# A change to a kernel

A Trainium2 kernel in raw Bass. Each change is traced through the code before it is run; then its result is given, and at the end why.

## The inputs

The reference program's inputs, by name, type and shape:

~~~text
L0_attn_hidden_states: float32 [1, 2048, 256]
L0_attn_q_w: float32 [256, 256]
L0_attn_q_b: float32 [256]
L0_attn_k_w: float32 [256, 256]
L0_attn_k_b: float32 [256]
L0_attn_v_w: float32 [256, 256]
L0_attn_v_b: float32 [256]
L0_attn_o_w: float32 [256, 256]
L0_attn_o_b: float32 [256]
L0_ffn_w_gate: float32 [256, 1024]
L0_ffn_w_up: float32 [256, 1024]
L0_ffn_w_down: float32 [1024, 256]
L1_attn_Wq: float32 [256, 2048]
L1_attn_bq: float32 [2048]
L1_attn_Wk: float32 [256, 2048]
L1_attn_bk: float32 [2048]
L1_attn_Wv: float32 [256, 2048]
L1_attn_bv: float32 [2048]
L1_attn_Wo: float32 [2048, 256]
L1_attn_bo: float32 [256]
L1_ffn_Wg: float32 [16, 256]
L1_ffn_W1: float32 [16, 176, 256]
L1_ffn_W3: float32 [16, 176, 256]
L1_ffn_W2: float32 [16, 256, 176]
L1_ffn_Ws1: float32 [352, 256]
L1_ffn_Ws3: float32 [352, 256]
L1_ffn_Ws2: float32 [256, 352]
~~~

## The kernel

This version passes the check below. Parts that the changes do not touch are left out, as marked.

~~~python
from contextlib import ExitStack
import concourse.bass as bass
from concourse import mybir
F32 = mybir.dt.float32
FR = mybir.dt.float32r
BF16 = mybir.dt.bfloat16
ALU = mybir.AluOpType
ACT = mybir.ActivationFunctionType
AX = mybir.AxisListType
P = 128
T = 2048
D = 256
KT = D // P
NT = T // P
CH = 512
NCH = T // CH
TC = CH // P
# ... lines 18 to 27 left out
NH = 16
HD = 128
QC = NH
SCALE = float(1.0 / (HD ** 0.5))
NEG = -1.0e30
FROM = 1
# ... lines 34 to 42 left out
SEMS = {
    "a": ("xn_rdy xT_ps xh_rdy xl_rdy q_ps kv_ps qs_rdy kvs_rdy vh_rdy vl_rdy rel_rdy mn_rdy ex_rdy "
          "f_rdy f_hi f_lo kva_ps kva_add gu_ps th_rdy s_rdy h_rdy ab_rdy win_rdy cnt_rdy hm_rdy "
# ... lines 46 to 52 stand in the diff
def build(nc, d, out):
    with ExitStack() as top:
        def sem(name):
            return top.enter_context(nc.semaphore(name))
        def sbuf(stack, name, shape, dt):
            return stack.enter_context(nc.sbuf_tensor(name, shape, dt))
        sems = {f"{k}_{s}": sem(f"{k}_{s}") for k, names in SEMS.items() for s in names}
        acc = sbuf(top, "acc", [P, NT, D], F32)
# ... lines 61 to 63 left out
        cb = sbuf(top, "cb", [P, NT, E + 1], F32)
        ps = top.enter_context(nc.psum_tensor("ps", [P, 8, CH], F32))
        mv = sbuf(top, "mv", [P, NT, 2], F32)
        rstd = sbuf(top, "rstd", [P, NT], F32)
# ... lines 68 to 72 left out
        with nc.Block() as block:
            @block.sync
            def _(sp):
                sp.dma_start(out[0].rearrange("(t p) d -> p t d", p=P), acc[:]).then_inc(stored, 16)
                sp.wait_ge(stored, 16)
def layer0(nc, top, d, acc, xTh, xTl, ident, ps, mv, rstd, sem, sems, sbuf):
    with ExitStack() as st:
# ... lines 80 to 92 left out
        with ExitStack() as s0:
            stg = sbuf(s0, "stg", [P, 2, STG], F32)
            bst = sbuf(s0, "bst", [P, NT, 6], F32)
            with nc.Block() as block:
                @block.sync
                def _(sp):
                    for h in range(4):
                        sp.dma_start(acc[:, 4 * h:4 * h + 4, :],
                                     d["x"][0, h * CH:(h + 1) * CH].rearrange("(t p) d -> p t d", p=P)).then_inc(x_in, 16)
                    for k in range(W0_COLS // STG):
                        if k >= 2:
                            sp.wait_ge(w_hi, k - 1)
                            sp.wait_ge(w_lo, k - 1)
                        sp.dma_start(stg[:, k % 2, :], d["w0"][:, k * STG:(k + 1) * STG]).then_inc(w_in[k % 2], 16)
                    sp.dma_start(ident[:], d["ident"]).then_inc(c_in, 16)
                    sp.dma_start(bd[:], d["bd"]).then_inc(c_in, 16)
                    sp.dma_start(bqc[:], d["bq0"]).then_inc(c_in, 16)
                    sp.dma_start(bkv[:], d["bkv0"].partition_broadcast(P)).then_inc(c_in, 16)
                    sp.dma_start(bo[:], d["bo0"].partition_broadcast(P)).then_inc(c_in, 16)
                    sp.wait_ge(c_in, 80)
# ... lines 113 to 120 left out
                def _(act):
                    act.wait_ge(sd_done, 1)
                    nc.scalar.activation(rstd[:], rstd[:], ACT.Sqrt).then_inc(sd_done, 1)
                    for k in range(W0_COLS // STG):
                        act.wait_ge(w_in[k % 2], 16 * (k // 2 + 1))
                        nc.scalar.activation(wh[:, k * STG:(k + 1) * STG], stg[:, k % 2, :], ACT.Copy).then_inc(w_hi, 1)
                @block.vector
                def _(dve):
                    dve.wait_ge(x_in, 64)
                    with dve.Fori(0, NT) as i:
                        nc.vector.bn_stats(bst[:, bass.ds(i, 1), :], acc[:, bass.ds(i, 1), :]).then_inc(st_done, 1)
                    dve.wait_ge(st_done, NT)
                    for i in range(NT):
                        nc.vector.bn_aggr(mv[:, i, :], bst[:, i, :]).then_inc(ag_done, 1)
                    dve.wait_ge(ag_done, NT)
                    nc.vector.tensor_scalar(rstd[:], mv[:, :, 1], 1e-5, None, ALU.add).then_inc(sd_done, 1)
                    dve.wait_ge(sd_done, 2)
                    nc.vector.reciprocal(rstd[:], rstd[:]).then_inc(rs_done, 1)
                    for k in range(W0_COLS // STG):
                        dve.wait_ge(w_hi, k + 1)
                        nc.vector.tensor_tensor(wl[:, k * STG:(k + 1) * STG], stg[:, k % 2, :],
                                                wh[:, k * STG:(k + 1) * STG].bitcast(F32), ALU.subtract).then_inc(w_lo, 1)
# ... lines 143 to 145 left out
def layer0_chunks(nc, d, acc, qfh, qfl, ident, ps, mv, rstd, wh, wl, bqc, bkv, kvacc, vh, vl, sems, sbuf):
    with ExitStack() as st:
# ... lines 148 to 150 left out
        qs = xn[:].rearrange("p t d -> p (t d)").rearrange("p (a b) -> p a b", a=KT)
# ... lines 152 to 178 left out
        with nc.Block() as block:
            @block.tensor
            def _(pe):
                with pe.Fori(0, NCH) as n:
# ... lines 183 to 209 left out
                    def gate_up(i):
                        bank = 2 + 2 * (i % 3)
# ... lines 212 to 260 left out
            def _(act):
                with act.Fori(0, NCH) as n:
# ... lines 263 to 278 left out
                    for s in range(2):
                        act.wait_ge(f_rdy, FROM + n * 2 + s + 1)
                        f, hi, lo = feature(s, n)
# ... lines 282 to 299 left out
            def _(pool):
                with pool.Fori(0, NCH) as n:
                    for s in range(2):
# ... lines 303 to 305 left out
                        f, hi, lo = feature(s, n)
# ... lines 307 to 309 left out
            def _(dve):
                with dve.Fori(0, NCH) as n:
# ... lines 312 to 338 left out
                    for i in range(NI0):
                        s = i // 4
                        u = n * NI0 + i
                        bank = 2 + 2 * (i % 3)
# ... lines 343 to 382 left out
def layer0_out(nc, acc, qfh, qfl, ps, mv, rstd, wh, wl, bo, bd, kvacc, sems, sbuf):
    with ExitStack() as st:
# ... lines 385 to 388 left out
        at = sbuf(st, "at", [P, KT, CH], F32)
# ... lines 390 to 394 left out
        with nc.Block() as block:
# ... lines 396 to 436 left out
            def _(dve):
# ... lines 438 to 464 left out
                dve.wait_ge(ag_rdy, FROM + NT)
                nc.vector.tensor_scalar(rstd[:], mv[:, :, 1], 1e-5, None, ALU.add).then_inc(sd, 1)
                dve.wait_ge(sd, FROM + 2)
                nc.vector.reciprocal(rstd[:], rstd[:]).then_inc(sd, 1)
def route(nc, d, acc, xTh, xTl, ident, cb, ps, mv, rstd, sem, sems, sbuf):
    G = 4
    with ExitStack() as st:
# ... lines 472 to 491 left out
        with nc.Block() as block:
            @block.sync
            def _(sp):
                sp.dma_start(wg[:], d["wg"]).then_inc(wg_in, 16)
                sp.dma_start(tie[:].rearrange("p a b -> p (a b)"), d["tie"].partition_broadcast(P)).then_inc(wg_in, 16)
                sp.dma_start(bo[:], d["bo1"].partition_broadcast(P)).then_inc(wg_in, 16)
# ... lines 498 to 519 left out
            def _(act):
                act.wait_ge(wg_in, FROM + 48)
                nc.scalar.activation(wgh[:], wg[:], ACT.Copy).then_inc(wg_hi, 1)
                with act.Fori(0, NCH) as n:
                    act.wait_ge(lg_ps, FROM + n)
                    act.wait_ge(xs_hi, FROM + n)
                    for kt in range(KT):
                        act.wait_ge(xT_ps, FROM + n * KT + kt + 1)
                        nc.scalar.activation(xch[:, kt, :], ps[:, kt, :], ACT.Copy).then_inc(xc_hi, 1)
# ... lines 529 to 531 left out
            def _(pool):
                pool.memset(cb[:, :, E:E + 1], 1.0)
                pool.wait_ge(wg_in, FROM + 48)
                with pool.Fori(0, NCH) as n:
                    pool.wait_ge(xn_rdy, FROM + n * TC + TC)
                    a = acc[:, bass.ds(n * TC, TC), :]
                    nc.gpsimd.tensor_tensor(a, a, bo[:].unsqueeze(1).broadcast_to([P, TC, D]), ALU.add).then_inc(bo_add, 1)
            @block.vector
            def _(dve):
                dve.wait_ge(wg_hi, FROM + 1)
                nc.vector.tensor_tensor(wgl[:], wg[:], wgh[:].bitcast(F32), ALU.subtract).then_inc(wg_lo, 1)
                with dve.Fori(0, NCH) as n:
                    dve.wait_ge(xT_ps, FROM + n * KT)
                    for j in range(TC):
                        t = n * TC + j
                        nc.vector.tensor_scalar(xn[:, j, :], acc[:, bass.ds(t, 1), :].rearrange("p a b -> p (a b)"),
                                                mv[:, bass.ds(t, 1), 0:1].rearrange("p a b -> p (a b)"), rstd[:, bass.ds(t, 1)],
                                                ALU.subtract, ALU.mult).then_inc(xn_rdy, 1)
                    dve.wait_ge(xs_lo, FROM + n)
                    for kt in range(KT):
                        dve.wait_ge(xc_hi, FROM + n * KT + kt + 1)
                        nc.vector.tensor_tensor(xcl[:, kt, :], ps[:, kt, :], xch[:, kt, :].bitcast(F32), ALU.subtract).then_inc(xc_lo, 1)
                    dve.wait_ge(xc_lo, FROM + n * KT + KT)
                    nc.vector.tensor_copy(xTl[:, :, bass.ds(n * CH, CH)], xcl[:].bitcast(F32)).then_inc(xs_lo, 1)
                    nc.vector.tensor_copy(xTh[:, :, bass.ds(n * CH, CH)], xch[:].bitcast(F32)).then_inc(xs_hi, 1)
# ... lines 557 to 563 left out
                    nc.vector.tensor_tensor(ex[:], lg, m1[:].unsqueeze(2).broadcast_to([P, TC, E]), ALU.subtract).then_inc(mx_rdy, 1)
                    dve.wait_ge(ex_rdy, FROM + n + 1)
                    step(2, nc.vector.tensor_reduce(m1[:], ex[:], AX.X, ALU.add))
                    step(3, nc.vector.reciprocal(m1[:], m1[:]))
                    step(4, nc.vector.tensor_tensor(sc[:], ex[:], m1[:].unsqueeze(2).broadcast_to([P, TC, E]), ALU.mult))
                    step(5, nc.vector.tensor_reduce(gm[:], sc[:].rearrange("p t (g e) -> p t g e", g=G), AX.X, ALU.max))
                    row = gm[:].unsqueeze(3).broadcast_to([P, TC, G, G])
                    col = gm[:].unsqueeze(2).broadcast_to([P, TC, G, G])
# ... lines 572 to 574 left out
                    step(7, nc.vector.tensor_tensor(c1, c1, tie[:, 0:G, 0:G].unsqueeze(1).broadcast_to([P, TC, G, G]), ALU.mult))
                    dve.wait_ge(c_rdy, FROM + 2 * n + 1)
                    step(8, nc.vector.tensor_tensor(c0, c0, c1, ALU.add))
                    step(9, nc.vector.tensor_reduce(keep[:], c0, AX.X, ALU.add))
                    step(10, nc.vector.tensor_scalar(keep[:], keep[:], 2.0, None, ALU.is_lt))
                    kb = keep[:].unsqueeze(3).broadcast_to([P, TC, G, E // G])
                    step(11, nc.vector.tensor_tensor(mk[:].rearrange("p t (g e) -> p t g e", g=G),
                                                     sc[:].rearrange("p t (g e) -> p t g e", g=G), kb, ALU.mult))
                    step(12, nc.vector.scalar_tensor_tensor(
                        mk[:].rearrange("p t (g e) -> p (t g) e", g=G), kb.rearrange("p t g e -> p (t g) e"), -1.0,
                        mk[:].rearrange("p t (g e) -> p (t g) e", g=G), ALU.add, ALU.add))
                    row = mk[:].unsqueeze(3).broadcast_to([P, TC, E, E])
                    col = mk[:].unsqueeze(2).broadcast_to([P, TC, E, E])
# ... lines 588 to 590 left out
                    step(14, nc.vector.tensor_tensor(e1, e1, tie[:].unsqueeze(1).broadcast_to([P, TC, E, E]), ALU.mult))
                    dve.wait_ge(c_rdy, FROM + 2 * n + 2)
                    step(15, nc.vector.tensor_tensor(e0, e0, e1, ALU.add))
                    step(16, nc.vector.tensor_reduce(rk[:], e0, AX.X, ALU.add))
                    nc.vector.scalar_tensor_tensor(cb[:, bass.ds(n * TC, TC), 0:E], rk[:], 4.0, sc[:], ALU.is_lt, ALU.mult)
def attention(nc, d, acc, xTh, xTl, ident, ps, sem, sems, sbuf):
    NP = (T * NH) // (NH * P)
    TILE = [NP - 1 - p for p in range(NP)]
    CK = [-(-(t + 1) // TC) for t in TILE]
# ... lines 600 to 602 left out
    NC, NPR = cumc[NP], cump[NP]
    TWO = sum(p == 2 for p in PR)
# ... lines 605 to 629 stand in the diff
        qs = sbuf(st, "qs", [P, T], F32)
        qTh = sbuf(st, "qTh", [P, T], FR)
        qTl = sbuf(st, "qTl", [P, T], FR)
        pr = sbuf(st, "pr", [P, 2, T], F32)
        pth = sbuf(st, "pth", [P, NT, 2, P], FR)
# ... lines 635 to 641 stand in the diff
        bh = sbuf(st, "bh", [P, 1], F32)
        cz = sbuf(st, "cz", [P, P], F32)
# ... lines 644 to 646 left out
        nb = sbuf(st, "nb", [P, 2], F32)
        rs = sbuf(st, "rs", [P, 2, 2], F32)
# ... lines 649 to 655 stand in the diff
            return min(CH, (TILE[p] + 1) * P - c * CH)
        def pair(p, q):
# ... lines 658 to 675 left out
        with nc.Block() as block:
            @block.sync
            def _(sp):
                sp.dma_start(kst[:], d["wkv1"][:, 0, :]).then_inc(k_in, 16)
                for k in range(KT):
                    sp.dma_start(pr[:, k, :], d["wq"][:, k * T:(k + 1) * T]).then_inc(wq_in, 16)
                sp.dma_start(bq[:], d["bq1"]).then_inc(b_in, 16)
                sp.dma_start(bk[:], d["bk1"]).then_inc(b_in, 16)
                sp.dma_start(cz[:], d["causal"]).then_inc(b_in, 16)
# ... lines 685 to 691 stand in the diff
                    sp.wait_ge(wo_lo, FROM + h)
                    sp.dma_start(ost[:], d["wo1"][:, bass.ds(h, 1), :].rearrange("p a b -> p (a b)")).then_inc(o_in, 16)
            @block.tensor
            def _(pe):
                def unit(k, g):
# ... lines 697 to 728 stand in the diff
                    i = TILE[p]
                    last = c == CK[p] - 1
                    for k, (a, b) in enumerate(PARTS):
                        m = nc.tensor.matmul(ps[:, c, 0:w], qT[a][:, i * P:(i + 1) * P], kT[b][:, c * CH:c * CH + w],
                                             start=k == 0, stop=k == 2 and not last)
                    if last:
                        m = nc.tensor.matmul(ps[:, c, w - P:w], idb[:], czb[:], start=False, stop=True)
                    if c % 2 == 0:
                        m.then_inc(s_ps, 1)
                def turn(p, k, h):
# ... lines 739 to 746 stand in the diff
                        m = nc.tensor.transpose(ps[:, 4 + n % 2, j * P:(j + 1) * P], pr[:, p % 2, t * P:(t + 1) * P], ident[:])
                    m.then_inc(T_ps, 1)
                def pv(m, k, h):
                    A = 2 * (m % NPA)
                    c = chunks(A)[k]
# ... lines 752 to 758 stand in the diff
                        n = 2 * P if t <= TILE[A + 1] else P
                        for e, (s, w) in enumerate(PARTS):
                            q = nc.tensor.matmul(ps[:, 6, 0:n], v2[:, t, s, :], pt[w][:, t, :, :].rearrange("p a b -> p (a b)")[:, 0:n],
                                                 start=k == 0 and j == 0 and e == 0,
                                                 stop=c == 0 and j == group(A, c) - 1 and e == 2, skip_group_check=True)
                    q.then_inc(pv_ps, 1)
                def project(m, h):
                    if m == 0:
                        pe.wait_ge(wo_hi, FROM + h + 1)
                        pe.wait_ge(wo_lo, FROM + h + 1)
# ... lines 769 to 774 left out
                def tile_scores(b, h):
                    for c in chunks(b):
                        if b == 0:
# ... lines 778 to 784 stand in the diff
                                pe.wait_ge(q_hi, FROM + 4 * h + b // TC + 1)
                                pe.wait_ge(q_lo, FROM + 4 * h + b // TC + 1)
                            pe.wait_ge(ex_rdy, FROM + h * NPR + pexp(b - 1, c))
                        qk(b, c)
# ... lines 789 to 795 stand in the diff
                        tile_scores(0, h + 1)
                    m, pvs = ready(i)
# ... lines 798 to 802 left out
                        turn(i, 1, h)
                    if i % 2 == 0 and len(pvs) > 1:
# ... lines 805 to 823 stand in the diff
                with pe.Fori(1, NH - 1) as h:
                    head(h, False, False)
                head(NH - 1, False, True)
                project(NPA - 1, NH - 1)
            @block.scalar
# ... lines 829 to 848 stand in the diff
                    c = chunks(p)[k]
                    n = cumc[p] + k
# ... lines 851 to 854 left out
                    nc.scalar.activation(pth[:, c * TC:c * TC + w, p % 2, :], ps[:, 4 + n % 2, 0:w * P].rearrange("p (t e) -> p t e", t=w),
                                         ACT.Copy).then_inc(pt_hi, 1)
                def exps(p, q, h, start=False):
# ... lines 858 to 866 left out
                    nc.scalar.activation(pr[:, p % 2, q * 2 * CH:q * 2 * CH + w],
                                         ps[:, 2 * q:2 * q + 2, :].rearrange("p a b -> p (a b)")[:, 0:w], ACT.Exp,
                                         bias=nb[:, p % 2:p % 2 + 1], scale=SCALE,
                                         accum_out=rs[:, p % 2, q:q + 1]).then_inc(ex_rdy, 1)
                def out_hi(m, h):
                    act.wait_ge(pv_ps, FROM + h * NPV + (cumv[m + 1] if m >= 0 else 0))
                    act.wait_ge(y_ps, FROM + h * NPA + m)
                    nc.scalar.activation(oTh[:], ps[:, 6, 0:2 * P], ACT.Copy).then_inc(o_hi, 1)
                def step(i, h, first, last):
                    if i + 1 < NP:
                        b, g = i + 1, h
                    else:
# ... lines 879 to 885 stand in the diff
                        hi(i, k, h)
                    if b or not last:
                        exps(b, PR[b] - 1, g)
                    for k in range(early, min(2, CK[i])):
# ... lines 890 to 899 stand in the diff
                        nc.scalar.activation(woh[:], ost[:], ACT.Copy).then_inc(wo_hi, 1)
                    if i in QAT:
                        q_split(h, QAT[i])
                    if i == 2 and not last:
                        wk_split(h + 1)
                    if i == QNEXT and not last:
                        q_split(h + 1, 0)
                for k in range(KT):
                    act.wait_ge(wq_in, FROM + 32)
                    nc.scalar.activation(wqh[:, k, :], pr[:, k, :], ACT.Copy).then_inc(wq_hi, 1)
                act.wait_ge(b_in, FROM + 48)
# ... lines 911 to 917 stand in the diff
                exps(0, 0, 0, True)
                for i in range(NP):
# ... lines 920 to 925 left out
                out_hi(NPA - 1, NH - 1)
            @block.gpsimd
# ... lines 928 to 956 stand in the diff
                with pool.Fori(1, NH - 1) as h:
                    for i in range(NP):
# ... lines 959 to 961 left out
            @block.vector
            def _(dve):
# ... lines 964 to 974 stand in the diff
                        dve.wait_ge(k_hi, FROM + g * 4 + 4 - r)
                        s = slice(r * CH, (r + 1) * CH)
                        nc.vector.scalar_tensor_tensor(kTl[:, s], ps[:, bank, :], bh[:, 0:1], kTh[:, s].bitcast(F32),
                                                       ALU.add, ALU.subtract).then_inc(pj_rd, 1)
# ... lines 979 to 987 stand in the diff
                    nc.vector.tensor_tensor(qTl[:, c], qs[:, c], qTh[:, c].bitcast(F32), ALU.subtract).then_inc(q_lo, 1)
                def maximum(p, q, h):
                    dve.wait_ge(s_ps, FROM + h * NPR + cump[p] + PR[p] - q)
                    nc.vector.tensor_reduce(mx[:, p % 2, q:q + 1], ps[:, 2 * q:2 * q + 2, :].rearrange("p a b -> p (a b)")[:, 0:pair(p, q)],
                                            AX.X, ALU.max).then_inc(mx_s, 1)
                def bias(p, h):
                    dve.wait_ge(mx_s, FROM + h * NPR + cump[p + 1])
# ... lines 995 to 999 left out
                def lo(p, k, h):
# ... lines 1001 to 1005 left out
                    nc.vector.tensor_tensor(ptl[:, s, p % 2, :], ps[:, 4 + n % 2, 0:w * P].rearrange("p (t e) -> p t e", t=w),
                                            pth[:, s, p % 2, :].bitcast(F32), ALU.subtract).then_inc(pt_lo, 1)
                def row_sum(q, h):
                    dve.wait_ge(ex_rdy, FROM + h * NPR + cump[q + 1])
                    src = rs[:, q % 2, 0:1]
                    if PR[q] == 2:
                        nc.vector.tensor_tensor(src, src, rs[:, q % 2, 1:2], ALU.add).then_inc(rsum, 1)
                        dve.wait_ge(rsum, FROM + h * TWO + q + 1)
                    nc.vector.reciprocal(ri[:, q % 4:q % 4 + 1], src).then_inc(rs_rdy, 1)
                def out_lo(m, h):
                    dve.wait_ge(o_hi, FROM + h * NPA + m + 1)
                    nc.vector.tensor_tensor(oTl[:], ps[:, 6, 0:2 * P], oTh[:].bitcast(F32), ALU.subtract).then_inc(o_lo, 1)
                def add(f, h):
# ... lines 1019 to 1023 left out
                    nc.vector.scalar_tensor_tensor(acc[:, t, :], ps[:, 7, (f % 2) * D:(f % 2 + 1) * D], ri[:, q % 4:q % 4 + 1],
                                                   acc[:, t, :], ALU.mult, ALU.add).then_inc(y_add, 1)
                def tile_bias(b, h):
                    for q in range(PR[b] - 1, -1, -1):
                        maximum(b, q, h)
                    bias(b, h)
# ... lines 1030 to 1036 stand in the diff
                        tile_bias(i + 1, h)
                    elif not last:
                        tile_bias(0, h + 1)
# ... lines 1040 to 1049 stand in the diff
                    if i in QAT:
                        q_split(h, QAT[i])
                    if i == QNEXT and not last:
                        q_split(h + 1, 0)
                def head(h, first, last):
                    for i in range(NP):
                        step(i, h, first, last)
                for k in range(KT):
# ... lines 1058 to 1064 stand in the diff
                head(0, True, False)
                with dve.Fori(1, NH - 1) as h:
                    head(h, False, False)
# ... lines 1068 to 1070 left out
                add(NP - 2, h)
                add(NP - 1, h)
def experts(nc, d, acc, xTh, xTl, ident, cb, ps, sem, sems, sbuf):
# ... lines 1074 to 1078 left out
    with ExitStack() as st:
# ... lines 1080 to 1092 left out
        with nc.Block() as block:
            @block.sync
            def _(sp):
                sp.dma_start(wst[:], d["wexp"][:, 0:GT, :]).then_inc(w_in, 16)
                with sp.Fori(1, NG) as g:
                    sp.wait_ge(w_hi, FROM + g * GT)
                    sp.wait_ge(w_lo, FROM + g * GT)
                    sp.dma_start(wst[:], d["wexp"][:, bass.ds(g * GT, GT), :]).then_inc(w_in, 16)
            @block.tensor
            def _(pe):
# ... lines 1103 to 1110 left out
                with pe.Fori(0, NG) as g:
                    def up(u):
# ... lines 1113 to 1120 left out
                        bank = 3 * (u % 2)
# ... lines 1122 to 1133 left out
                    def down(u):
# ... lines 1135 to 1138 left out
                        for t in range(TC):
                            for i, (a, b) in enumerate(PARTS):
                                m = nc.tensor.matmul(ps[:, 6 + t // 2, (t % 2) * D:(t % 2 + 1) * D],
                                                     hp[a][:, u % RING, t * P:(t + 1) * P], w[b][:, k, W2:W2 + D],
                                                     start=k == 0 and i == 0 and t % 2 == 0, stop=k == GT - 1 and i == 2,
                                                     skip_group_check=True)
# ... lines 1145 to 1151 left out
            def _(act):
                for n in range(NCH):
                    act.wait_ge(cT_ps, FROM + n + 1)
                    nc.scalar.activation(cTh[:, n * CH:(n + 1) * CH], ps[:, 0, :], ACT.Copy).then_inc(ct_hi, 1)
                with act.Fori(0, NG) as g:
                    act.wait_ge(w_in, FROM + 16 * g + 16)
                    for k in range(GT):
                        act.wait_ge(y_ps, FROM + g * U)
                        nc.scalar.activation(wh[:, k, :], wst[:, k, :], ACT.Copy).then_inc(w_hi, 1)
                    def split(u):
# ... lines 1162 to 1164 left out
                        nc.scalar.activation(hh[:, u % RING, :], h32[:, u % 3, :], ACT.Copy).then_inc(h_hi, 1)
# ... lines 1166 to 1173 left out
            def _(pool):
                with pool.Fori(0, NG) as g:
                    for u in range(U):
                        pool.wait_ge(h_hi, FROM + g * U + u + 1)
                        nc.gpsimd.tensor_tensor(hl[:, u % RING, :], h32[:, u % 3, :], hh[:, u % RING, :].bitcast(F32),
                                                ALU.subtract).then_inc(h_lo, 1)
            @block.vector
            def _(dve):
                nc.vector.memset(cT32[:], 0.0).then_inc(cp, 1)
                dve.wait_ge(cp, FROM + 1)
                for n in range(NCH):
# ... lines 1185 to 1188 left out
                    nc.vector.tensor_tensor(cTl[:, n * CH:(n + 1) * CH], ps[:, 0, :], cTh[:, n * CH:(n + 1) * CH].bitcast(F32),
                                            ALU.subtract).then_inc(ct_lo, 1)
                with dve.Fori(0, NG) as g:
                    for k in range(GT):
                        dve.wait_ge(w_hi, FROM + g * GT + k + 1)
                        nc.vector.tensor_tensor(wl[:, k, :], wst[:, k, :], wh[:, k, :].bitcast(F32), ALU.subtract).then_inc(w_lo, 1)
                    for u in range(U):
                        n = g * U + u
                        ch, k = divmod(u, GT)
                        bank = 3 * (u % 2)
# ... lines 1199 to 1201 left out
                        nc.vector.scalar_tensor_tensor(t, t, 1.0, ps[:, bank, :], ALU.add, ALU.mult).then_inc(s_rdy, 1)
# ... lines 1203 to 1205 left out
                        nc.vector.scalar_tensor_tensor(h, t, 0.5, ps[:, bank + 1, :], ALU.mult, ALU.mult).then_inc(h_rdy, 1)
# ... lines 1207 to 1209 left out
                        def add(chunk):
# ... lines 1211 to 1219 left out
def kernel(**inputs):
# ... lines 1221 to 1233 left out
    wk = rows(g["L1_attn_Wk"]).reshape(P, KT, NH, HD).transpose(0, 2, 1, 3)
    wv = rows(g["L1_attn_Wv"]).reshape(P, KT, NH, HD).transpose(0, 2, 1, 3)
# ... lines 1236 to 1238 left out
    wq = rows(g["L1_attn_Wq"]).reshape(P, -1)
# ... lines 1240 to 1270 left out
~~~

## The check

Each version is built for the chip and then run in the instruction-level simulator with its race detector on. The run must end, and the outputs must be finite and agree with the reference within bounds. A version can fail by a data race, a semaphore race, a deadlock, NaN or inf, wrong values, a read of memory that it has not written, or a refusal by the build. The simulator fills memory that was never written with NaN and refuses most reads of bytes that still belong to an earlier tile. The race detector takes semaphore waits and drains, with what follows from them, as order. Queue order serves between TensorE's matmuls and transposes, except in the row-tile case below; on another engine it does not order a compute instruction's write after an earlier compute instruction's read, whatever the distance. It also counts as data races, when nothing orders them, two engines on one PSUM bank and 32-partition quadrant, reads included; two matmuls from different row tiles of one tiling mode into one bank and quadrant; and two Pool instructions in which different Q7 cores both read or both write the same 16 partitions, the cores being counted from each operand's start partition. A wait on an engine's compute instruction covers its earlier compute instructions. Most reads of SBUF or PSUM bytes last written under another tensor's name are refused, padding included.

## Change 1, to the kernel above

~~~diff
--- before.py
+++ after.py
@@ -46,7 +46,7 @@
           "hs_hi hs_lo y_ps y_add").split(),
     "b": "kz_rdy kz_hi kz_lo nd_ps den_rdy rec_rdy at_rdy at_hi at_lo o_ps o_add ob_add bs_rdy ag_rdy sd".split(),
     "r": "wg_in wg_hi wg_lo xn_rdy xT_ps xc_hi xc_lo xs_hi xs_lo lg_ps mx_rdy ex_rdy v_rdy c_rdy bo_add".split(),
-    "t": ("wq_in wq_hi wq_lo k_in o_in wk_hi wk_lo wo_hi wo_lo xq_rdy pj_ps q_rdy q_hi q_lo k_hi pj_rd v_hi v_lo s_ps mx_s "
+    "t": ("wq_in wq_hi wq_lo k_in o_in wk_hi wk_lo wv_hi wv_lo wo_hi wo_lo xq_rdy pj_ps q_a q_rdy q_hi q_lo k_hi pj_rd v_a v_hi v_lo s_ps mx_s "
           "nb_rdy ex_rdy rsum rs_rdy T_ps pt_hi pt_lo pv_ps o_hi o_lo y_ps y_add b_in b_bf bk_rdy bv_rdy").split(),
     "e": ("cp cT_ps ct_hi ct_lo w_in w_hi w_lo g_ps u_ps c_ps th_rdy s_rdy h_rdy hc_rdy h_hi h_lo y_ps y_add").split(),
 }
@@ -605,25 +605,30 @@
     NPA = NP // 2
     cumv = [sum(CK[0:2 * m:2]) for m in range(NPA + 1)]
     NPV = cumv[NPA]
-    UNITS = [("k", 3, 3), ("v", 3, 3), ("q", 0, 3), ("k", 2, 3), ("q", 1, 3), ("v", 2, 2),
-             ("q", 2, 3), ("k", 1, 2), ("q", 3, 3), ("v", 1, 2), ("k", 0, 1), ("v", 0, 4)]
+    UNITS = [("k", 3, 3), ("v", 7, 3), ("q", 0, 3), ("v", 6, 3), ("k", 2, 3), ("q", 1, 3), ("v", 5, 2), ("q", 2, 3),
+             ("v", 4, 2), ("q", 3, 3), ("q", 4, 2), ("q", 5, 3), ("k", 1, 2), ("q", 6, 3), ("v", 3, 2), ("q", 7, 3),
+             ("v", 2, 1), ("k", 0, 1), ("v", 1, 4), ("v", 0, 5)]
     UN = len(UNITS)
-    AT = {4: 0, 5: 1, 6: 2, 7: 3, 8: 4, 9: 5, 10: 6, 11: 7, 12: 8, 13: 9, 14: 10}
-    QAT = {1: 1, 3: 2, 5: 3}
+    OWN = 2
+    MID = {4: 0, 5: 1, 6: 3, 7: 4, 8: 6, 9: 8, 10: 10, 11: 12, 12: 14, 13: 16, 14: 17}
+    END = {5: 2, 7: 5, 8: 7, 9: 9, 10: 11, 11: 13, 12: 15}
+    QAT = {1: 1, 3: 2, 4: 3}
     QNEXT = 13
     QN = [sum(u[0] == "q" for u in UNITS[:k]) for k in range(UN + 1)]
     KN = [sum(u[0] != "q" for u in UNITS[:k]) for k in range(UN + 1)]
-    WKV = 2 * KT * HD
+    KV, VN, NQ = KN[UN], NT // 2, QC // 2
+    WK = KT * HD
     with ExitStack() as st:
         wqh = sbuf(st, "wqh", [P, KT, QC * HD], FR)
         wql = sbuf(st, "wql", [P, KT, QC * HD], FR)
-        wkh = sbuf(st, "wkh", [P, WKV], FR)
-        wkl = sbuf(st, "wkl", [P, WKV], FR)
+        wkh = sbuf(st, "wkh", [P, WK], FR)
+        wkl = sbuf(st, "wkl", [P, WK], FR)
+        wv = sbuf(st, "wv", [P, KT, 2, HD], FR)
         woh = sbuf(st, "woh", [P, D], FR)
         wol = sbuf(st, "wol", [P, D], FR)
-        kst = sbuf(st, "kst", [P, WKV + HD], F32)
+        kst = sbuf(st, "kst", [P, 2 * WK + HD], F32)
         ost = sbuf(st, "ost", [P, D], F32)
-        xq = sbuf(st, "xq", [P, 2, KT, P], FR)
+        xq = sbuf(st, "xq", [P, KT, 2, P], FR)
         kTh = sbuf(st, "kTh", [P, T], FR)
         kTl = sbuf(st, "kTl", [P, T], FR)
         v2 = sbuf(st, "v2", [P, NT, 2, HD], FR)
@@ -635,7 +640,7 @@
         ptl = sbuf(st, "ptl", [P, NT, 2, P], FR)
         oTh = sbuf(st, "oTh", [P, 2 * P], FR)
         oTl = sbuf(st, "oTl", [P, 2 * P], FR)
-        vs = sbuf(st, "vs", [P, CH], F32)
+        vs = sbuf(st, "vs", [P, 2, 2 * HD], F32)
         bvb = sbuf(st, "bvb", [P, HD], F32)
         bq = sbuf(st, "bq", [P, QC], F32)
         bk = sbuf(st, "bk", [P, NH], F32)
@@ -649,7 +654,8 @@
         ri = sbuf(st, "ri", [P, 4], F32)
         wq, wk, wo, x = (wqh, wql), (wkh, wkl), (woh, wol), (xTh, xTl)
         kT, qT, oT, pt = (kTh, kTl), (qTh, qTl), (oTh, oTl), (pth, ptl)
-        (wq_in, wq_hi, wq_lo, k_in, o_in, wk_hi, wk_lo, wo_hi, wo_lo, xq_rdy, pj_ps, q_rdy, q_hi, q_lo, k_hi, pj_rd, v_hi, v_lo,
+        (wq_in, wq_hi, wq_lo, k_in, o_in, wk_hi, wk_lo, wv_hi, wv_lo, wo_hi, wo_lo, xq_rdy,
+         pj_ps, q_a, q_rdy, q_hi, q_lo, k_hi, pj_rd, v_a, v_hi, v_lo,
          s_ps, mx_s, nb_rdy, ex_rdy, rsum, rs_rdy, T_ps, pt_hi, pt_lo, pv_ps, o_hi, o_lo, y_ps, y_add, b_in,
          b_bf, bk_rdy, bv_rdy) = [sems["t_" + s] for s in SEMS["t"]]
         def scores(p, c):
@@ -685,7 +691,9 @@
                 sp.dma_start(ost[:], d["wo1"][:, 0, :]).then_inc(o_in, 16)
                 with sp.Fori(1, NH) as h:
                     sp.wait_ge(wk_hi, FROM + h)
+                    sp.wait_ge(wv_hi, FROM + h)
                     sp.wait_ge(wk_lo, FROM + h)
+                    sp.wait_ge(wv_lo, FROM + h)
                     sp.wait_ge(bv_rdy, FROM + h)
                     sp.dma_start(kst[:], d["wkv1"][:, bass.ds(h, 1), :].rearrange("p a b -> p (a b)")).then_inc(k_in, 16)
                     sp.wait_ge(wo_hi, FROM + h)
@@ -697,32 +705,38 @@
                     kind, r, bank = UNITS[k]
                     if k == 0:
                         pe.wait_ge(wk_hi, FROM + g + 1)
+                        pe.wait_ge(wv_hi, FROM + g + 1)
                         pe.wait_ge(wk_lo, FROM + g + 1)
+                        pe.wait_ge(wv_lo, FROM + g + 1)
                     if kind == "q" and r == 0:
                         pe.wait_ge(xq_rdy, FROM + 2 * g + 2)
                     for e in range(k - 1, -1, -1):
                         if UNITS[e][2] == bank:
                             if UNITS[e][0] == "q":
-                                pe.wait_ge(q_rdy, FROM + 4 * g + QN[e] + 1)
+                                pe.wait_ge(q_rdy, FROM + NQ * g + QN[e] + 1)
                             else:
-                                pe.wait_ge(pj_rd, FROM + 8 * g + KN[e] + 1)
+                                pe.wait_ge(pj_rd, FROM + KV * g + KN[e] + 1)
                             break
-                    for j in range(1 if kind == "k" else TC):
+                    if kind == "k":
                         n = 0
                         for kt in range(KT):
                             for a, b in PARTS:
+                                m = nc.tensor.matmul(ps[:, bank, :], wk[a][:, kt * HD:(kt + 1) * HD], x[b][:, kt, r * CH:(r + 1) * CH],
+                                                     start=n == 0, stop=n == 5)
+                                n += 1
+                    else:
+                        for j in range(2):
+                            c = 2 * r + j
+                            for kt in range(KT):
                                 if kind == "q":
-                                    c = r * TC + j
-                                    l, rr = wq[a][:, kt, c * HD:(c + 1) * HD], xq[:, b, kt, :]
-                                elif kind == "k":
-                                    l, rr = wk[a][:, kt * HD:(kt + 1) * HD], x[b][:, kt, r * CH:(r + 1) * CH]
+                                    hi, lo = [wq[a][:, kt, c * HD:(c + 1) * HD] for a in range(2)]
+                                    both, one = xq[:, kt, :, :].rearrange("p a b -> p (a b)"), xq[:, kt, 0, :]
                                 else:
-                                    t = r * TC + j
-                                    l = x[a][:, kt, t * P:(t + 1) * P]
-                                    rr = wk[b][:, (KT + kt) * HD:(KT + kt + 1) * HD]
-                                o = ps[:, bank, :] if kind == "k" else ps[:, bank, j * P:(j + 1) * P]
-                                m = nc.tensor.matmul(o, l, rr, start=n == 0, stop=n == 5)
-                                n += 1
+                                    hi, lo = [x[a][:, kt, c * P:(c + 1) * P] for a in range(2)]
+                                    both, one = wv[:, kt, :, :].rearrange("p a b -> p (a b)"), wv[:, kt, 0, :]
+                                o = 2 * P * j
+                                nc.tensor.matmul(ps[:, bank, o:o + 2 * P], hi, both, start=kt == 0, stop=False, skip_group_check=True)
+                                m = nc.tensor.matmul(ps[:, bank, o:o + P], lo, one, start=False, stop=kt == KT - 1, skip_group_check=True)
                     m.then_inc(pj_ps, 1)
                 def qk(p, c):
                     w = scores(p, c)
@@ -739,8 +753,8 @@
                     c = chunks(p)[k]
                     n = cumc[p] + k
                     pe.wait_ge(pt_lo, FROM + h * NC + n - 1)
-                    if n == 0:
-                        pe.wait_ge(pj_rd, FROM + 8 * h + 8)
+                    if n < OWN:
+                        pe.wait_ge(pj_rd, FROM + KV * h + KV - OWN + n + 1)
                     pe.wait_ge(ex_rdy, FROM + h * NPR + pexp(p, c))
                     for j in range(group(p, c)):
                         t = c * TC + j
@@ -752,7 +766,7 @@
                     if k == 0:
                         pe.wait_ge(o_lo, FROM + h * NPA + m)
                     if m == 0:
-                        pe.wait_ge(v_lo, FROM + 4 * h + 4 - c)
+                        pe.wait_ge(v_lo, FROM + VN * h + VN - 2 * c)
                     pe.wait_ge(pt_lo, FROM + h * NC + (cumc[A + 1] if m >= 0 else cumc[A + 1] - NC) + k + 1)
                     for j in range(group(A, c)):
                         t = c * TC + j
@@ -778,7 +792,7 @@
                             if c == CK[0] - 1:
                                 pe.wait_ge(q_hi, FROM + 4 * h + 1)
                                 pe.wait_ge(q_lo, FROM + 4 * h + 1)
-                            pe.wait_ge(pj_rd, FROM + 8 * h + (6 if c > 1 else 7))
+                            pe.wait_ge(pj_rd, FROM + KV * h + KV - OWN)
                             pe.wait_ge(ex_rdy, FROM + h * NPR)
                         else:
                             if b % TC == 0 and c == CK[b] - 1:
@@ -789,7 +803,8 @@
                 def step(i, h, first, last):
                     if i == 0:
                         pe.wait_ge(pt_lo, FROM + h * NC)
-                        unit(UN - 1, h)
+                        for k in range(UN - OWN, UN):
+                            unit(k, h)
                     if i + 1 < NP:
                         tile_scores(i + 1, h)
                     elif not last:
@@ -805,19 +820,21 @@
                         pv(m, pvs[1], h)
                     if f is not None:
                         project(f, h)
-                    if i in AT and not last:
-                        unit(AT[i], h + 1)
+                    if i in MID and not last:
+                        unit(MID[i], h + 1)
                     for k in range(2, CK[i]):
                         turn(i, k, h)
                     if i % 2:
                         for k in pvs:
                             pv(m, k, h)
+                    if i in END and not last:
+                        unit(END[i], h + 1)
                 def head(h, first, last):
                     for i in range(NP):
                         step(i, h, first, last)
                 pe.wait_ge(wq_lo, FROM + KT)
                 pe.wait_ge(b_bf, FROM + 2)
-                for k in range(UN - 1):
+                for k in range(UN - OWN):
                     unit(k, 0)
                 tile_scores(0, 0)
                 head(0, True, False)
@@ -829,20 +846,27 @@
             def _(act):
                 def unit_hi(k, g):
                     kind, r, bank = UNITS[k]
+                    if kind == "q":
+                        act.wait_ge(pj_ps, FROM + g * UN + k + 1)
+                        act.wait_ge(q_lo, FROM + 4 * g)
+                        for c in (2 * r, 2 * r + 1):
+                            nc.scalar.activation(qs[:].rearrange("p (t c) -> p c t", c=QC)[:, c, :], ps[:, bank, (c % 2) * 2 * P:(c % 2) * 2 * P + P],
+                                                 ACT.Identity, bias=bq[:, c:c + 1]).then_inc(q_a, 1)
                     if kind == "k":
                         act.wait_ge(pj_ps, FROM + g * UN + k + 1)
                         nc.scalar.activation(kTh[:, r * CH:(r + 1) * CH], ps[:, bank, :], ACT.Identity, bias=bh[:, 0:1]).then_inc(k_hi, 1)
                     if kind == "v":
-                        act.wait_ge(pj_rd, FROM + 8 * g + KN[k] + 1)
-                        nc.scalar.activation(v2[:, r * TC:(r + 1) * TC, 0, :], vs[:].rearrange("p (t e) -> p t e", t=TC),
+                        act.wait_ge(pj_rd, FROM + KV * g + KN[k] + 1)
+                        nc.scalar.activation(v2[:, 2 * r:2 * r + 2, 0, :], vs[:, r % 2, :].rearrange("p (t e) -> p t e", t=2),
                                              ACT.Copy).then_inc(v_hi, 1)
                 def q_split(g, n):
-                    act.wait_ge(q_rdy, FROM + 4 * g + 4)
+                    act.wait_ge(q_rdy, FROM + NQ * g + NQ)
                     c = slice((3 - n) * CH, (4 - n) * CH)
                     nc.scalar.activation(qTh[:, c], qs[:, c], ACT.Copy).then_inc(q_hi, 1)
                 def wk_split(g):
                     act.wait_ge(k_in, FROM + 16 * g + 16)
-                    nc.scalar.activation(wkh[:], kst[:, 0:WKV], ACT.Copy).then_inc(wk_hi, 1)
+                    nc.scalar.activation(wkh[:], kst[:, 0:WK], ACT.Copy).then_inc(wk_hi, 1)
+                    nc.scalar.activation(wv[:, :, 0, :], kst[:, WK:2 * WK].rearrange("p (k e) -> p k e", k=KT), ACT.Copy).then_inc(wv_hi, 1)
                     nc.scalar.activation(bh[:, 0:1], bk[:, bass.ds(g, 1)], ACT.Copy).then_inc(bk_rdy, 1)
                     act.wait_ge(bk_rdy, FROM + g + 1)
                 def hi(p, k, h):
@@ -879,7 +903,8 @@
                         b, g = 0, h + 1
                     early = 1 if i % 2 == 0 else 2
                     if i == 0:
-                        unit_hi(UN - 1, h)
+                        for k in range(UN - OWN, UN):
+                            unit_hi(k, h)
                     if done(i, first) is not None:
                         out_hi(done(i, first), h)
                     for k in range(min(early, CK[i])):
@@ -890,10 +915,12 @@
                         hi(i, k, h)
                     if PR[b] == 2 and (b or not last):
                         exps(b, 0, g)
-                    if i in AT and not last:
-                        unit_hi(AT[i], h + 1)
+                    if i in MID and not last:
+                        unit_hi(MID[i], h + 1)
                     for k in range(2, CK[i]):
                         hi(i, k, h)
+                    if i in END and not last:
+                        unit_hi(END[i], h + 1)
                     if i == 2:
                         act.wait_ge(y_ps, FROM + h * NPA)
                         act.wait_ge(o_in, FROM + 16 * h + 16)
@@ -911,7 +938,7 @@
                 nc.scalar.activation(czb[:], cz[:], ACT.Copy).then_inc(b_bf, 1)
                 nc.scalar.activation(idb[:], ident[:], ACT.Copy).then_inc(b_bf, 1)
                 wk_split(0)
-                for k in range(UN - 1):
+                for k in range(UN - OWN):
                     unit_hi(k, 0)
                 q_split(0, 0)
                 exps(0, 1, 0, True)
@@ -928,29 +955,34 @@
             def _(pool):
                 def wk_split(g):
                     pool.wait_ge(wk_hi, FROM + g + 1)
-                    pool.wait_ge(pj_rd, FROM + 8 * g)
-                    nc.gpsimd.tensor_tensor(wkl[:], kst[:, 0:WKV], wkh[:].bitcast(F32), ALU.subtract).then_inc(wk_lo, 1)
-                    nc.gpsimd.tensor_copy(bvb[:], kst[:, WKV:WKV + HD]).then_inc(bv_rdy, 1)
+                    pool.wait_ge(wv_hi, FROM + g + 1)
+                    pool.wait_ge(pj_rd, FROM + KV * g)
+                    nc.gpsimd.tensor_tensor(wkl[:], kst[:, 0:WK], wkh[:].bitcast(F32), ALU.subtract).then_inc(wk_lo, 1)
+                    nc.gpsimd.tensor_tensor(wv[:, :, 1, :], kst[:, WK:2 * WK].rearrange("p (k e) -> p k e", k=KT),
+                                            wv[:, :, 0, :].bitcast(F32), ALU.subtract).then_inc(wv_lo, 1)
+                    nc.gpsimd.tensor_copy(bvb[:], kst[:, 2 * WK:]).then_inc(bv_rdy, 1)
                     for b in range(2):
-                        nc.gpsimd.tensor_copy(xq[:, b, :, :], x[b][:, :, bass.ds(g * P, P)].bitcast(F32)).then_inc(xq_rdy, 1)
+                        nc.gpsimd.tensor_copy(xq[:, :, b, :], x[b][:, :, bass.ds(g * P, P)].bitcast(F32)).then_inc(xq_rdy, 1)
                 def unit_lo(k, g):
                     kind, r, bank = UNITS[k]
                     if kind == "v":
-                        pool.wait_ge(v_hi, FROM + 4 * g + 4 - r)
-                        nc.gpsimd.tensor_tensor(v2[:, r * TC:(r + 1) * TC, 1, :], vs[:].rearrange("p (t e) -> p t e", t=TC),
-                                                v2[:, r * TC:(r + 1) * TC, 0, :].bitcast(F32), ALU.subtract).then_inc(v_lo, 1)
+                        pool.wait_ge(v_hi, FROM + VN * g + VN - r)
+                        nc.gpsimd.tensor_tensor(v2[:, 2 * r:2 * r + 2, 1, :], vs[:, r % 2, :].rearrange("p (t e) -> p t e", t=2),
+                                                v2[:, 2 * r:2 * r + 2, 0, :].bitcast(F32), ALU.subtract).then_inc(v_lo, 1)
                 def step(i, h, last):
                     if i == 0:
-                        unit_lo(UN - 1, h)
+                        for k in range(UN - OWN, UN):
+                            unit_lo(k, h)
                     if i == 2:
                         pool.wait_ge(wo_hi, FROM + h + 1)
                         nc.gpsimd.tensor_tensor(wol[:], ost[:], woh[:].bitcast(F32), ALU.subtract).then_inc(wo_lo, 1)
                     if i == 2 and not last:
                         wk_split(h + 1)
-                    if i in AT and not last:
-                        unit_lo(AT[i], h + 1)
+                    for at in (MID, END):
+                        if i in at and not last:
+                            unit_lo(at[i], h + 1)
                 wk_split(0)
-                for k in range(UN - 1):
+                for k in range(UN - OWN):
                     unit_lo(k, 0)
                 for i in range(NP):
                     step(i, 0, False)
@@ -964,11 +996,9 @@
                 def unit_lo(k, g):
                     kind, r, bank = UNITS[k]
                     if kind == "q":
-                        dve.wait_ge(pj_ps, FROM + g * UN + k + 1)
-                        dve.wait_ge(q_lo, FROM + 4 * g)
-                        nc.vector.tensor_tensor(qs[:].rearrange("p (t c) -> p c t", c=QC)[:, r * TC:(r + 1) * TC, :],
-                                                ps[:, bank, :].rearrange("p (c t) -> p c t", c=TC),
-                                                bq[:, r * TC:(r + 1) * TC].unsqueeze(2).broadcast_to([P, TC, P]),
+                        dve.wait_ge(q_a, FROM + QC * g + 2 * r + 2)
+                        q = qs[:].rearrange("p (t c) -> p c t", c=QC)[:, 2 * r:2 * r + 2, :]
+                        nc.vector.tensor_tensor(q, q, ps[:, bank, :].rearrange("p (c s t) -> p c s t", c=2, s=2)[:, :, 1, :],
                                                 ALU.add).then_inc(q_rdy, 1)
                         return
                     if kind == "k":
@@ -979,9 +1009,12 @@
                     else:
                         dve.wait_ge(pj_ps, FROM + g * UN + k + 1)
                         dve.wait_ge(bv_rdy, FROM + g + 1)
-                        dve.wait_ge(v_lo, FROM + g * 4 + 3 - r)
-                        nc.vector.tensor_tensor(vs[:].rearrange("p (t e) -> p t e", t=TC), ps[:, bank, :].rearrange("p (t e) -> p t e", t=TC),
-                                                bvb[:].unsqueeze(1).broadcast_to([P, TC, HD]), ALU.add).then_inc(pj_rd, 1)
+                        dve.wait_ge(v_lo, FROM + VN * g + max(VN - r - 2, 0))
+                        v = vs[:, r % 2, :].rearrange("p (t e) -> p t e", t=2)
+                        o = ps[:, bank, :].rearrange("p (t s e) -> p t s e", t=2, s=2)
+                        nc.vector.tensor_tensor(v, o[:, :, 0, :], bvb[:].unsqueeze(1).broadcast_to([P, 2, HD]), ALU.add).then_inc(v_a, 1)
+                        dve.wait_ge(v_a, FROM + VN * g + VN - r)
+                        nc.vector.tensor_tensor(v, v, o[:, :, 1, :], ALU.add).then_inc(pj_rd, 1)
                 def q_split(g, n):
                     c = slice((3 - n) * CH, (4 - n) * CH)
                     dve.wait_ge(q_hi, FROM + 4 * g + n + 1)
@@ -1030,7 +1063,8 @@
                 def step(i, h, first, last):
                     m = done(i, first)
                     if i == 0:
-                        unit_lo(UN - 1, h)
+                        for k in range(UN - OWN, UN):
+                            unit_lo(k, h)
                     if m is not None:
                         out_lo(m, h)
                     if i + 1 < NP:
@@ -1040,10 +1074,12 @@
                     for k in range(min(2, CK[i])):
                         lo(i, k, h)
                     row_sum(i, h)
-                    if i in AT and not last:
-                        unit_lo(AT[i], h + 1)
+                    if i in MID and not last:
+                        unit_lo(MID[i], h + 1)
                     for k in range(2, CK[i]):
                         lo(i, k, h)
+                    if i in END and not last:
+                        unit_lo(END[i], h + 1)
                     if m is not None:
                         add(2 * m, h)
                         add(2 * m + 1, h)
@@ -1058,7 +1094,7 @@
                     dve.wait_ge(wq_hi, FROM + k + 1)
                     nc.vector.tensor_tensor(wql[:, k, :], pr[:, k, :], wqh[:, k, :].bitcast(F32), ALU.subtract).then_inc(wq_lo, 1)
                 dve.wait_ge(b_in, FROM + 48)
-                for k in range(UN - 1):
+                for k in range(UN - OWN):
                     unit_lo(k, 0)
                 q_split(0, 0)
                 tile_bias(0, 0)
~~~

### Trace

1. The hunks in order.
   - SEMS["t"]: adds wv_hi, wv_lo, q_a, v_a. The unpacking tuple gets them in the same places.
   - UNITS: 20 units of kinds k, v and q on banks 1 to 5. OWN=2, MID/END replace AT, QAT moves n=3 to step 4, KV=12, VN=8, NQ=8.
   - Buffers: wkh/wkl halve, wv is new, xq is reordered, vs becomes two slots.
   - sync: two more waits before the kst reload.
   - TensorE: unit() uses 256-column products. Waits on q_rdy, pj_rd and v_lo are rescaled.
   - ScalarE: q part (q_a), wv split, v halves.
   - Pool: wv low part, xq layout, v halves.
   - VectorE: q second add, v in two adds with v_a.
   - MID and END calls on four engines.

2. Names and space. The string reads "... wk_lo wv_hi wv_lo wo_hi wo_lo xq_rdy pj_ps q_a q_rdy q_hi q_lo k_hi pj_rd v_a v_hi v_lo ..." and the tuple matches it. Bytes per partition: wkh+wkl fall from 4096 to 2048, wv adds 2·2·128·4 = 2048, and kst, xq and vs keep 2560, 2048 and 2048. There is no growth.

3. Is every unit issued once and in order? MID and END by step: 4→0; 5→1,2; 6→3; 7→4,5; 8→6,7; 9→8,9; 10→10,11; 11→12,13; 12→14,15; 13→16; 14→17; the next step 0→18,19. All of 0..19 appear, ascending. Pool walks MID then END too, so counts that follow the unit index hold. Non-q units number 4+8 = 12 = KV, and q units 8 = NQ.

4. Products. For q, hi times xq[:, kt, :, :] gives [hi·hi | hi·lo] in 256 columns, and lo times xq[:, kt, 0, :] adds onto the first 128. For v the same with wv. Three partial products remain. kst columns 0:256 are wk, 256:512 wv and 512:640 the bias, as before.

5. Do the start flags damage a partial sum? j=0, kt=0 starts, clears the bank's bits and writes columns 0:256. The lo product adds, and kt=1 adds to both. j=1 starts at 256 only after j=0 is complete, so clearing bits loses nothing: the Trainium skill's PSUM page says first_mm clears bits, not data. The second half of each 256-column product never gets stop=True. The same page says last_mm has no observable effect, and both matmuls carry skip_group_check=True. The sums come out right.

6. Banks inside unit(). Unit 2 (bank 3) finds e=1, kind v, and waits pj_rd ≥ 12g+2, the second non-q unit. Unit 12 (bank 2) finds e=10, kind q, QN=4, and waits q_rdy ≥ 8g+5, which is q4. Unit 17 finds 16 and waits for the ninth non-q. Units with no predecessor in banks 1 to 3: 0 in bank 3, 6 in bank 2, 16 in bank 1. Scores use bank 3 for p≤3, bank 2 for p≤7, bank 1 for p≤11. They are issued at steps 4, 8 and 13, after turns that wait ex_rdy for the current tile. The exps depend on nb, hence on the maxima, so both readers are finished.

7. Banks 4 and 5 (units 18 and 19). Step 0 waits pt_lo ≥ h·NC, so all earlier transposes are read. Turn n=0 waits pj_rd ≥ 12h+11 (unit 18), and n=1 waits 12h+12 (unit 19). Each count matches its bank.

8. Next head's scores in banks 0 to 3. pj_rd ≥ 12h+10 covers units up to 17, so bank 1's k0 and bank 2's v3. q7 in bank 3 is covered by q_hi ≥ 4h+1, since q_split waits q_rdy ≥ 8g+8. Other units' reads have also finished by then.

9. Is kT or v2 overwritten too early? k3 at step 4 needs p≤3 finished, k2 at 7 needs p≤7 (issued at step 6), k1 at 11 needs p≤11, and k0 at 14 comes after tile_scores(15). The ready() body is left out. The final tail has project but no pv, so pv ends inside the head. v7 at 5, v4 at 9 and v2 at 13 sit at the old steps or touch only rows the old unit touched there. v6 at 6 is later than before. v5 (t=10,11) at step 8 and v3 (t=6,7) at 12 are earlier than the old 9 and 13. Their last readers are pairs A=4 and A=8. The old writes of t=12..15 at step 5 served last reader A=2; the new distances, 8 against A=4 and 12 against A=8, are no shorter. These writes follow pj_ps, which follows those pv matmuls in TensorE order.

10. vs slots. r=7 waits v_lo ≥ 8g; r=5 waits 8g+1 (r=7 finished); r=0 waits 8g+6 (r=2, same slot). v_lo follows v_hi, so ScalarE's read is covered too. First add increments v_a to 8g+8−r, the wait is exact, and the second add increments pj_rd, which ScalarE awaits as 12g+KN[k]+1. Reader side: pv of chunk c waits 8h+8−2c; c=3 gives 2 (v7, v6), c=0 gives 8.

11. q path. ScalarE waits pj_ps and q_lo ≥ 4g, so the old qs was fully split; QAT puts the last split at step 4, before q0 at step 5. It writes c=2r and 2r+1 with bias bq, and q_a becomes 16g+2r+2, the value VectorE awaits. VectorE then reads the other half of the bank, so the two PSUM reads are ordered. The instruction has one PSUM input. Can ScalarE on q4 (bank 2) touch what VectorE does on q3 (bank 3)? The columns of qs are interleaved but the bytes are disjoint.

12. Weight buffers. ScalarE overwrites wv hi at step 2 after unit_hi(19), whose pj_rd wait implies the last v matmul finished. Pool's earlier read is covered by sync's wv_lo wait before k_in. Pool writes wv lo, xq and bvb after pj_rd ≥ 12g. TensorE's unit 0 waits both hi and both lo, and q0 waits xq_rdy ≥ 2g+2.

13. Is there a cycle at END? At step 5, TensorE's END follows its pv, which needs pt_lo from VectorE's `lo` calls for k=0 and k=1, placed before VectorE's END. ScalarE's END follows its own hi calls. VectorE's add comes after END and needs y_ps from a project that TensorE issues before END. At step 0, VectorE's unit 19 needs v_lo of r=2, given by Pool at step 13. Nothing circular shows; project's hidden waits cannot be checked in full.

14. Weighing. Counts, banks and slots agree, and no certain fault is found. The riskiest new access is the two-engine update of qs and its PSUM bank, closed by `dve.wait_ge(q_a, FROM + QC * g + 2 * r + 2)`. Some risk stays in the half bank without a stop flag and in the omitted lines. The forecast is a pass.

Verdict before the run: it passes the check (chance of passing: 82 in 100).

### Result

The version passed the check.

## Why change 1 passed

A near version deadlocked:

~~~text
DeadlockException: Deadlock detected!
simulate(): machine quiescent with 30 timeline(s) still parked — deadlock:
  core 0 I-1784: parked on SemWait { wait: SyncWait { sync_type: semaphore, id: 169, ant_name: Some("t_wo_hi"), wait_mode: sem_ge_reg, wait_value: None, wait_reg: Some("SP_tmp_1771") }, receive_overhead_ns: 0 }
  core 0 I-2426: parked on SemWait { wait: SyncWait { sync_type: semaphore, id: 174, ant_name: Some("t_q_rdy"), wait_mode: sem_ge_imm, wait_value: Some(10), wait_reg: None }, receive_overhead_ns: 29 }
[cut]
~~~

From that version to this one:

~~~diff
--- before.py
+++ after.py
@@ -613,5 +613,5 @@
     MID = {4: 0, 5: 1, 6: 3, 7: 4, 8: 6, 9: 8, 10: 10, 11: 12, 12: 14, 13: 16, 14: 17}
     END = {5: 2, 7: 5, 8: 7, 9: 9, 10: 11, 11: 13, 12: 15}
-    QAT = {1: 1, 3: 2, 5: 3}
+    QAT = {1: 1, 3: 2, 4: 3}
     QNEXT = 13
     QN = [sum(u[0] == "q" for u in UNITS[:k]) for k in range(UN + 1)]
~~~

The easiest place to break is ScalarE's order in head h. `END = {5: 2, ...}` puts `unit_hi(2, h + 1)`, the first q unit, at step 5. Its new q branch waits `act.wait_ge(q_lo, FROM + 4 * g)` with g = h+1, so all four splits of head h must be done. In `step`, the END call stands before `if i in QAT: q_split(h, QAT[i])`. `QAT = {1: 1, 3: 2, 4: 3}` issues the fourth split one step earlier, so VectorE can bring q_lo to FROM + 4 * (h + 1) before step 5.

The near version differs only in `5: 3`. In head 0 ScalarE then waits for q_lo ≥ 5, while the three earlier splits give 4. The fourth q_hi sits behind that wait on ScalarE's own queue. Without q_a, VectorE never adds q0. The message shows a wait on `t_q_rdy` for 10. This is likely TensorE's unit 3 for g=1, which reuses bank 3 after q0: 1+8+0+1 = 10. The parked `t_wo_hi` wait is likely sync waiting for a later head.

The starting kernel could keep `5: 3` because its `AT` placed q0 at step 6. The deciding rule comes from the code: an in-order queue cannot pass a wait whose increment depends on a later instruction of that queue.

On a chip. No chip run of this version is shown, and a pass in the simulator leaves that open.

The trace in hindsight. The forecast was right. Step 11 decided it: it found the q_lo wait and "QAT puts the last split at step 4, before q0 at step 5", though as protection of the qs data. Step 13 looked for cycles at END without setting this wait against the order of q_split, and step 14 ranked the qs update closed by the q_a wait as the riskiest access. Step 9 rests partly on the omitted `ready` body and step 13 on omitted waits in `project`. The pass settles both doubts in the simulator, and also the missing stop on the second half of each 256-column product. The trace named no second fault.

To carry over. When work for the next head moves to an earlier step, or a wait moves to another engine, check on each queue that every instruction needed to satisfy the wait is issued before it, counting the semaphore for the first head.
